# A change to a kernel

A Trainium2 kernel in raw Bass. Each change is traced through the code before it is run; then its result is given, and at the end why.

## The inputs

The reference program's inputs, by name, type and shape:

~~~text
L0_attn_x: float32 [32, 256, 128]
L0_attn_A: float32 [32, 32]
L0_attn_Bm: float32 [32, 32]
L0_attn_C: float32 [128, 32]
L0_attn_D: float32 [128]
L0_attn_W_in: float32 [32, 128]
L0_attn_b_in: float32 [32]
L0_ffn_gate_w: float32 [8, 128]
L0_ffn_gate_b: float32 [8]
L0_ffn_w1: float32 [8, 512, 128]
L0_ffn_b1: float32 [8, 512]
L0_ffn_w2: float32 [8, 128, 512]
L0_ffn_b2: float32 [8, 128]
L1_attn_Wqkv_w: float32 [3072, 128]
L1_attn_Wqkv_b: float32 [3072]
L1_attn_Wo_w: float32 [128, 1024]
L1_attn_Wo_b: float32 [128]
L1_attn_ghost: float32 [16]
L1_ffn_Wq: float32 [128, 128]
L1_ffn_bq: float32 [128]
L1_ffn_Wk: float32 [128, 128]
L1_ffn_bk: float32 [128]
L1_ffn_Wv: float32 [128, 128]
L1_ffn_bv: float32 [128]
L1_ffn_Wo: float32 [128, 128]
L1_ffn_bo: float32 [128]
L1_ffn_ln1_g: float32 [128]
L1_ffn_ln1_b: float32 [128]
L1_ffn_ln2_g: float32 [128]
L1_ffn_ln2_b: float32 [128]
L1_ffn_gate_w: float32 [128, 8]
L1_ffn_gate_b: float32 [8]
L1_ffn_W1: float32 [8, 128, 512]
L1_ffn_b1: float32 [8, 512]
L1_ffn_W2: float32 [8, 512, 128]
L1_ffn_b2: float32 [8, 128]
~~~

## The kernel

This version passes the check below. Parts that the changes do not touch are left out, as marked.

~~~python
from contextlib import ExitStack, contextmanager
import concourse.bass as bass
from concourse import mybir
ALU = mybir.AluOpType
ACT = mybir.ActivationFunctionType
F32 = mybir.dt.float32
BF16 = mybir.dt.bfloat16
I32 = mybir.dt.int32
AX_X = mybir.AxisListType.X
P = 128
BATCH, SEQ, D = 32, 256, 128
TOKENS = BATCH * SEQ
TILES = TOKENS // P
EXPERTS, HIDDEN = 8, 512
HC = HIDDEN // P
SLOTS = 256
EPS = 1e-5
CHUNKS = 4
CT = TILES // CHUNKS
N_STATE = 32
NEG = -1.0e30
NBUF = 4
def expert_tiles(assigned):
    n = assigned // SLOTS + EXPERTS - 1
    return -(-n // NBUF) * NBUF
class Chain:
    def __init__(self, eng, sem):
        self.eng, self.sem, self.n = eng, sem, 0
# ... lines 29 to 32 left out
def over(ap, n, axis):
    a = ap.unsqueeze(axis)
    shape = list(a.shape)
    shape[axis] = n
    return a.to_broadcast(shape)
# ... lines 38 to 41 left out
def clear(nc, t):
    nc.clear_and_free_semaphores(t["semaphores"])
    nc.all_engine_barrier()
    t["semaphores"] = []
def constants(nc, t):
    with semaphore(nc, t, "const_step") as step, nc.Block() as block:
        @block.gpsimd
        def _(pool):
# ... lines 50 to 60 left out
            link(nc.gpsimd.affine_select(out=t["future_k"][:], in_=t["zero_b"][:], compare_op=ALU.is_ge,
                                         fill=NEG, base=0, pattern=[[1, P]], channel_multiplier=-1))
            link(nc.gpsimd.iota(t["rank8"][:], pattern=[[-1, EXPERTS]], base=EXPERTS, channel_multiplier=0,
                                allow_small_or_imprecise_dtypes=True))
            n = t["tile_no"].shape[1]
# ... lines 66 to 72 stand in the diff
        self.step = sem(name + "_dve_step")
        self.centred, self.squared = sem(name + "_centred"), sem(name + "_squared")
        self.summed, self.rooted = sem(name + "_summed"), sem(name + "_rooted")
        self.sq = sb(name + "_sq", [P, CT, D], F32)
        self.mean = sb(name + "_mean", [P, CT], F32)
# ... lines 78 to 80 left out
    def vector(self, link, c, src, out):
# ... lines 82 to 84 left out
        nc.vector.tensor_tensor(out, src, over(self.mean[:], D, 2), ALU.subtract).then_inc(self.centred, 1)
        link.eng.wait_ge(self.squared, c + 1)
        nc.vector.tensor_reduce(self.var[:], self.sq[:], AX_X, ALU.add).then_inc(self.summed, 1)
# ... lines 88 to 90 left out
    def scalar(self, act, c, out, eps):
# ... lines 92 to 97 left out
        nc.scalar.activation(self.std[:], self.var[:], ACT.Sqrt, bias=eps, scale=1.0 / D).then_inc(self.rooted, 1)
# ... lines 99 to 104 left out
def route(nc, dve, link, t, r, n_assign, n_tiles, counted, ready):
    n = n_assign * TILES
    dve.wait_ge(counted, 1)
    flat = lambda x: x[:].rearrange("p t e -> p (t e)")
    ps = lambda x: x[:, 0:n_assign, :].rearrange("p b n -> p (b n)")
    link(nc.vector.tensor_copy(flat(r["total"]), ps(r["ps_total"])))
# ... lines 111 to 120 left out
    link(nc.vector.tensor_tensor_scan(r["last"][:], t["ones"][:, 0:EXPERTS], r["count"][:], 0.0,
                                      ALU.mult, ALU.add))
    link(nc.vector.tensor_tensor(r["base"][:], r["last"][:], r["count"][:], ALU.subtract))
    link(nc.vector.tensor_scalar(r["base"][:], r["base"][:], float(SLOTS), None, ALU.mult))
# ... lines 125 to 127 left out
    link(nc.vector.tensor_copy(r["slot"][:], r["slot_f"][:]))
    link(nc.vector.tensor_tensor(r["ended"][:], over(t["tile_no"][0:1, 0:n_tiles], EXPERTS, 2),
                                 over(r["last"][0:1, :], n_tiles, 1), ALU.is_ge))
# ... lines 131 to 133 left out
def route_counts(nc, pe, t, r, n_assign, counted):
# ... lines 135 to 138 left out
        last = nc.tensor.matmul(r["ps_total"][:, a, :], t["ones"][:], part, start=True, stop=True)
    last.then_inc(counted, 1)
def route_buffers(sb, pb, n_assign, n_tiles, keep, tag):
    n = n_assign * TILES
    return dict(
        keep,
        chosen=sb("chosen" + tag, [P, n, EXPERTS], F32), total=sb("total" + tag, [P, n, EXPERTS], F32),
        upto=sb("upto" + tag, [P, n, EXPERTS], F32), count=sb("count" + tag, [P, EXPERTS], F32),
        count_i=sb("count_i" + tag, [P, EXPERTS], I32), last=sb("last" + tag, [P, EXPERTS], F32),
        base=sb("base" + tag, [P, EXPERTS], F32), slot_f=sb("slot_f" + tag, [P, n], F32),
        ended=sb("ended" + tag, [1, n_tiles, EXPERTS], F32), expert_f=sb("expert_f" + tag, [1, n_tiles], F32),
        ps_rank=pb("ps_rank" + tag, [P, n_assign, 512], F32), ps_total=pb("ps_total" + tag, [P, n_assign, 512], F32))
def layer0_front(nc, t, d):
    with ExitStack() as ctx:
        def sb(name, shape, dt):
            return ctx.enter_context(nc.sbuf_tensor(name, shape, dt))
        def pb(name, shape, dt):
            return ctx.enter_context(nc.psum_tensor(name, shape, dt))
        def sem(name):
            return ctx.enter_context(semaphore(nc, t, name))
        x, xn, s = t["x"], t["xn"], t["s"]
# ... lines 160 to 171 left out
        h = sb("h", [P, 8, SEQ], F32)
        logits = sb("logits", [P, TILES, EXPERTS], F32)
# ... lines 174 to 184 stand in the diff
        step_done, h_ready = sem("step_done"), sem("h_ready")
        s_done, s_ready = sem("s_done"), sem("s_ready")
        g_done, g_ready = sem("g_done"), sem("g_ready")
        chosen_ready, counted, routed = sem("chosen_ready"), sem("counted"), sem("routed")
        dve_step = sem("dve_step")
        GROUPS = TILES // 4
        with nc.Block() as block:
            @block.sync
            def _(sp):
                for c in range(CHUNKS):
                    sp.dma_start(x[:, c * CT:(c + 1) * CT, :],
                                 d["x"].rearrange("(t p) d -> p t d", p=P)[:, c * CT:(c + 1) * CT, :])\
                      .then_inc(x_in[c], 16)
                sp.wait_ge(w_zero, 5)
                for g in range(4):
# ... lines 200 to 203 left out
                    sp.dma_start(cpad[q, g, :], d["CT"]).then_inc(w_in, 16)
                    sp.dma_start(b_in[q, :], d["b_in"]).then_inc(w_in, 16)
                sp.dma_start(win[:], d["W_inT"]).then_inc(w_in, 16)
# ... lines 207 to 232 stand in the diff
                for c in range(CHUNKS):
                    norm.scalar(act, c, xn[:, c * CT:(c + 1) * CT, :], t["eps"][:])
                    for g in range(4 * c, 4 * c + 4):
                        act.wait_ge(tr_done, g + 1)
                        nc.scalar.activation(xnT[:, g * 512:(g + 1) * 512], ps[:, g % 2, :],
                                             ACT.Copy).then_inc(xnT_ready, 1)
# ... lines 239 to 244 left out
                for c in range(4):
                    act.wait_ge(ub_done, c + 1)
                    nc.scalar.activation(hf[:, c * 512:(c + 1) * 512], ps[:, 4 + c % 2, :],
                                         ACT.Copy).then_inc(h0_ready, 1)
                for k in range(7):
                    act.wait_ge(sq_done, k + 1)
                    nc.scalar.activation(pw[:, k + 1, :], ps[:, k % 2, 0:P], ACT.Copy).then_inc(pw_ready, 1)
                    nc.scalar.activation(pwT[:, k + 1, :], ps[:, k % 2, P:2 * P], ACT.Copy).then_inc(pw_ready, 1)
# ... lines 253 to 259 left out
                        last = nc.tensor.transpose(ps[:, g % 2, i * P:(i + 1) * P], xn[:, 4 * g + i, :], t["ident"][:])
# ... lines 261 to 316 left out
            def _(dve):
                link = Chain(dve, dve_step)
                dve.wait_ge(w_zero, 5)
                for c in range(CHUNKS):
# ... lines 321 to 323 left out
                    nc.vector.tensor_copy(best[:, 0:1], t["eps"][:]).then_inc(xn_ready, 1)
                dve.wait_ge(w_in, W_ALL)
                for k in range(8):
                    d_ = 1 << k
                    for c in range(4):
# ... lines 329 to 334 left out
                        nc.vector.tensor_tensor(part, psv, part, ALU.add).then_inc(h_ready, 1)
                for q in range(GROUPS):
                    dve.wait_ge(s_done, q + 1)
                    nc.vector.tensor_tensor(s[:, 4 * q:4 * q + 4, :],
                                            ps[:, 4 + q % 2, :].rearrange("p (i d) -> p i d", d=D),
                                            over(d_bc[:], 4, 1), ALU.add).then_inc(s_ready, 1)
                for q in range(GROUPS):
                    dve.wait_ge(g_done, q + 1)
                    nc.vector.tensor_tensor(logits[:, 4 * q:4 * q + 4, :],
                                            ps[:, q % 2, :].rearrange("p (i d) -> p i d", d=P)[:, :, 0:EXPERTS],
                                            over(gb[:], 4, 1), ALU.add).then_inc(g_ready, 1)
                dve.wait_ge(g_ready, GROUPS)
                dve.wait_ge(xn_ready, CHUNKS)
                first_of(nc, link, r["chosen"][:], logits[:], best[:], r["total"][:], t["rank8"][:], TILES)
                nc.vector.tensor_copy(norm.mean[:, 0:1], t["eps"][:]).then_inc(chosen_ready, 1)
                route(nc, dve, link, t, r, 1, n_tiles, counted, routed)
def wait(eng, sem, value):
    if not isinstance(value, int) or value > 0:
        eng.wait_ge(sem, value)
def loaded(eng, sems, n, j, each=16):
    eng.wait_ge(sems[j], each * (n // NBUF + 1) if isinstance(n, int) else each // NBUF * (n - j) + each)
def experts(nc, t, d, tag, n_tiles, act_fn, expert):
    with ExitStack() as ctx:
        def sb(name, shape, dt):
            return ctx.enter_context(nc.sbuf_tensor(name + tag, shape, dt))
        def pb(name, shape, dt):
            return ctx.enter_context(nc.psum_tensor(name + tag, shape, dt))
        def sem(name):
            return ctx.enter_context(semaphore(nc, t, name + tag))
# ... lines 364 to 372 stand in the diff
        ps_x, ps_h, ps_y = (many(2, pb, n, s, F32) for n, s in (("ps_x", [P, 512]), ("ps_h", [P, 2, 512]),
                                                                ("ps_y", [P, 512])))
# ... lines 375 to 380 stand in the diff
            return not isinstance(n, int) or 0 <= n < n_tiles
        def loop(eng, step):
            for j in range(NBUF):
                step(j, j)
            with eng.Fori(1, groups - 1) as i:
                for j in range(NBUF):
                    step(NBUF * i + j, j)
            for j in range(NBUF):
                step(n_tiles - NBUF + j, j)
        with nc.Block() as block:
            @block.sync
            def _(sp):
                def load(n, j):
# ... lines 394 to 399 stand in the diff
                    wait(sp, y_ready, n - NBUF + 1)
                    sp.dma_start(w[j][:], d["w" + tag][bass.ds(e, 1)].rearrange("o p n -> p (o n)"))\
                      .then_inc(w_in[j], 16)
                for n in range(NBUF):
                    load(n, n)
                for j in range(NBUF):
                    load(NBUF + j, j)
                with sp.Fori(1, groups - 1) as i:
                    for j in range(NBUF):
# ... lines 409 to 421 stand in the diff
                    wait(act, down, n - 1)
                    loaded(act, w_in, n, j)
# ... lines 424 to 437 left out
            def _(dve):
                def turned(n, j):
                    dve.wait_ge(tr_done, n + 1)
                    wait(dve, up_b, n - 1)
                    nc.vector.tensor_copy(xT[j % 2][:], ps_x[j % 2][:, 0:SLOTS]).then_inc(xT_ready, 1)
                def hidden(n, j):
# ... lines 444 to 446 left out
                    for c in (2, 3):
                        ins = nc.vector.tensor_scalar(
                            hid[j % 2][:, c, :], ps_h[j % 2][:, 1, (c - 2) * SLOTS:(c - 1) * SLOTS],
                            w[j][:, B1 + c:B1 + c + 1], 0.0, ALU.add, ALU.max)
# ... lines 451 to 459 stand in the diff
                def step(n, j):
                    if exists(n + 2):
                        turned(n + 2, (j + 2) % NBUF)
# ... lines 463 to 469 left out
                loop(dve, step)
            @block.tensor
            def _(pe):
                def turn(n, j):
# ... lines 474 to 480 stand in the diff
                    loaded(pe, w_in, n, j)
                    for c in range(HC):
# ... lines 483 to 511 left out
def layer0_join(nc, t, d):
    with ExitStack() as ctx:
        def sb(name, shape, dt):
            return ctx.enter_context(nc.sbuf_tensor(name, shape, dt))
        def pb(name, shape, dt):
            return ctx.enter_context(nc.psum_tensor(name, shape, dt))
        def sem(name):
            return ctx.enter_context(semaphore(nc, t, name))
        x, xn, s = t["x"], t["xn"], t["s"]
# ... lines 521 to 524 left out
        got = [sem(f"got{c}") for c in range(CHUNKS)]
        gated, xn_ready = sem("gated"), sem("xn1_ready")
        tr_done, xnT_ready, xnT_out = sem("tr1_done"), sem("xnT1_ready"), [sem(f"xnT_out{i}") for i in range(4)]
        dve_step, x_out = sem("dve1_step"), sem("x_out")
        GROUPS = TILES // 4
# ... lines 530 to 543 stand in the diff
                for c in range(CHUNKS):
                    if c + 1 < CHUNKS:
                        silu(c + 1)
                    norm.scalar(act, c, xn[:, c * CT:(c + 1) * CT, :], t["eps"][:])
                    for q in range(4 * c, 4 * c + 4):
# ... lines 549 to 551 left out
                        nc.scalar.activation(xnT[:, q % 4, :], ps[:, q % 4, :], ACT.Copy).then_inc(xnT_ready, 1)
# ... lines 553 to 559 left out
                        last = nc.tensor.transpose(ps[:, q % 4, i * P:(i + 1) * P], xn[:, 4 * q + i, :], t["ident"][:])
                    last.then_inc(tr_done, 1)
            @block.sync
            def _(sp):
# ... lines 564 to 571 left out
                sp.wait_ge(x_out, 16 * CHUNKS)
            @block.vector
            def _(dve):
                link = Chain(dve, dve_step)
                for c in range(CHUNKS):
# ... lines 577 to 581 left out
                    nc.vector.tensor_copy(norm.mean[:, 0:1], t["eps"][:]).then_inc(xn_ready, 1)
# ... lines 583 to 594 left out
def by_fours(eng, count, step, last=4):
# ... lines 596 to 602 left out
def small_attention(nc, t, d):
    with ExitStack() as ctx:
        def sb(name, shape, dt):
            return ctx.enter_context(nc.sbuf_tensor("f_" + name, shape, dt))
        def pb(name, shape, dt):
            return ctx.enter_context(nc.psum_tensor("f_" + name, shape, dt))
        def sem(name):
            return ctx.enter_context(semaphore(nc, t, "f_" + name))
        def many(n, make, name, *more):
            return [make(f"{name}{b}", *more) for b in range(n)]
        H, T, N = HEADS_B, SEQ, BATCH
# ... lines 614 to 626 left out
        prob = many(2, sb, "prob", [P, 4, 2 * T], F32)
        o = many(2, sb, "o", [P, 4, T], F32)
        rec = sb("rec", [P, 2, H], F32)
        on = sb("on", [P, 2, D], F32)
        onT = sb("onT", [P, T], F32)
        ps_s, ps_t = (many(2, pb, n, [P, 2 * T], F32) for n in ("ps_s", "ps_t"))
# ... lines 633 to 639 left out
        st_done, exp_done, o_done, o_ready = sem("st_done"), sem("exp_done"), sem("o_done"), sem("o_ready")
        oT_done, rec_done, on_ready = sem("oT_done"), sem("rec_done"), sem("on_ready")
        back_done, onT_ready, z_done, z_ready = sem("back_done"), sem("onT_ready"), sem("z_done"), sem("z_ready")
        STACKED = 16 * 2 * len(PAIRS)
        W_ALL, FILLS = 16 * 8, 4 * 3 + 2 * 2
        def exists(m):
            return not isinstance(m, int) or 0 <= m < N
        def stages(m, j):
            return lambda k: (m + k, (j + k) % 4)
        with nc.Block() as block:
# ... lines 650 to 722 left out
            def _(act):
# ... lines 724 to 742 left out
                def turned(q, j):
                    act.wait_ge(mT_done, q + 1)
                    if exists(q - 4):
                        loaded(act, max_in, q - 4, j)
                    nc.scalar.activation(mT[j][:], ps_m[0:3 * H, 0:T], ACT.Copy).then_inc(mT_ready, 1)
# ... lines 748 to 775 left out
            def _(dve):
# ... lines 777 to 800 left out
                def divide(m, r):
                    rows = ps_r[:].rearrange("p (h c) -> p h c", c=32)
                    dve.wait_ge(oT_done, 2 * m + r + 1)
                    wait(dve, on_ready, 2 * m + r - 1)
                    nc.vector.reciprocal(rec[:, r, :], rows[:, :, 8]).then_inc(rec_done, 1)
                    dve.wait_ge(rec_done, 2 * m + r + 1)
                    wait(dve, back_done, m)
                    nc.vector.tensor_tensor(on[:, r, :].rearrange("p (h c) -> p h c", c=8), rows[:, :, 0:8],
                                            over(rec[:, r, :], 8, 2), ALU.mult).then_inc(on_ready, 1)
# ... lines 810 to 912 left out
                        last = nc.tensor.transpose(ps_m[:, r * P:(r + 1) * P], on[:, r, :], t["ident"][:])
# ... lines 914 to 967 left out
def layer1_route(nc, t, d):
    with ExitStack() as ctx:
        def sb(name, shape, dt):
            return ctx.enter_context(nc.sbuf_tensor(name, shape, dt))
        def pb(name, shape, dt):
            return ctx.enter_context(nc.psum_tensor(name, shape, dt))
        def sem(name):
            return ctx.enter_context(semaphore(nc, t, "r1_" + name))
        xn, s = t["xn"], t["s"]
# ... lines 977 to 979 left out
        prob = sb("prob1", [P, TILES, EXPERTS], F32)
        best, total = sb("best1", [P, TILES], F32), sb("total1s", [P, TILES], F32)
        norm = Norm(nc, sem, sb, "n2")
        ps = pb("ps_x1", [P, 2, 512], F32)
        n_tiles = expert_tiles(2 * TOKENS)
        r = route_buffers(sb, pb, 2, n_tiles, dict(slot=t["slot1"], expert=t["expert1"]), "1")
        ps_g = pb("ps_g1", [P, 2, 512], F32)
# ... lines 987 to 993 stand in the diff
            @block.sync
            def _(sp):
# ... lines 996 to 999 left out
                for c in range(CHUNKS):
                    sp.wait_ge(x1_ready, c + 1)
                    sp.dma_start(d["x1_rows"].rearrange("(t p) d -> p t d", p=P)[:, c * CT:(c + 1) * CT, :],
                                 xn[:, c * CT:(c + 1) * CT, :]).then_inc(x1_out, 16)
                sp.wait_ge(x1_out, 16 * CHUNKS)
# ... lines 1005 to 1015 stand in the diff
                    norm.scalar(act, c, s[:, c * CT:(c + 1) * CT, :], t["eps"][:])
                    for q in range(4 * c, 4 * c + 4):
# ... lines 1018 to 1020 left out
                        nc.scalar.activation(xT[:, q % 2, :], ps[:, q % 2, :], ACT.Copy).then_inc(xT_ready, 1)
                act.wait_ge(shifted, 1)
                nc.scalar.activation(prob[:], prob[:], ACT.Exp).then_inc(exp_ready, 1)
            @block.tensor
            def _(pe):
# ... lines 1026 to 1040 left out
                        last = nc.tensor.transpose(ps[:, q % 2, i * P:(i + 1) * P], xn[:, 4 * q + i, :], t["ident"][:])
# ... lines 1042 to 1045 left out
                pe.wait_ge(chosen_ready, 1)
                route_counts(nc, pe, t, r, 2, counted)
            @block.vector
            def _(dve):
# ... lines 1050 to 1069 left out
                nc.vector.tensor_tensor(prob[:], prob[:], over(best[:], EXPERTS, 2), ALU.subtract).then_inc(shifted, 1)
# ... lines 1071 to 1084 left out
                nc.vector.tensor_copy(best[:, 0:1], t["eps"][:]).then_inc(chosen_ready, 1)
                route(nc, dve, link, t, r, 2, n_tiles, counted, routed)
HEADS_A, DH_A = 16, 64
PAIRS_A = HEADS_A // 2
QKV = HEADS_A * DH_A
def causal_attention(nc, t, d):
    with ExitStack() as ctx:
        def sb(name, shape, dt):
            return ctx.enter_context(nc.sbuf_tensor("a_" + name, shape, dt))
        def pb(name, shape, dt):
            return ctx.enter_context(nc.psum_tensor("a_" + name, shape, dt))
        def sem(name):
            return ctx.enter_context(semaphore(nc, t, "a_" + name))
        def many(n, make, name, *more):
            return [make(f"{name}{b}", *more) for b in range(n)]
        T, N, HP = SEQ, BATCH, PAIRS_A
# ... lines 1101 to 1103 left out
        bq, bq_s, bk = sb("bq", [P, HP], F32), sb("bq_s", [P, HP], F32), sb("bk", [P, HP], F32)
        bv, bo = sb("bv", [P, QKV], F32), sb("bo", [P, D], F32)
        ghost = sb("ghost", [P, HEADS_A], F32)
        slab = many(2, sb, "slab", [P, T], F32)
# ... lines 1108 to 1114 stand in the diff
        ps_q, ps_t, ps_o = pb("ps_q", [P, 512], F32), pb("ps_t", [P, 2, 512], F32), pb("ps_o", [P, 512], F32)
        w_in, scaled_bias, slab_in = sem("w_in"), sem("scaled_bias"), many(2, sem, "slab_in")
        qk_done, qk_ready = sem("qk_done"), sem("qk_ready")
# ... lines 1118 to 1125 stand in the diff
            return not isinstance(m, int) or 0 <= m < N
        def ago(m, b, p, k):
            return (m, b, p - k) if p >= k else (m - 1, 1 - b, p - k + HP)
        def loop(eng, pair):
            def step(m, b, more):
                for p in range(HP):
                    pair(m, b, p)
            pipelined(eng, N, step)
            for p in range(OUT + 1):
                pair(N, 0, p)
# ... lines 1136 to 1141 left out
        with nc.Block() as block:
            @block.sync
            def _(sp):
                def load(q, b):
                    wait(sp, qk_done, HP * (q - 1))
                    sp.dma_start(slab[b][:], d["xnT"][:, bass.ds(q * T, T)]).then_inc(slab_in[b], 16)
# ... lines 1148 to 1155 left out
                    if more >= 2:
                        load(m + 2, b)
# ... lines 1158 to 1170 stand in the diff
                    act.wait_ge(qk_done, HP * m + p + 1)
                    wait(act, s_done, HP * m + p - 1)
# ... lines 1173 to 1175 left out
                def exps(m, b, p):
                    act.wait_ge(max_ready, HP * m + p + 1)
                    wait(act, t_done, HP * m + p - 3)
                    wait(act, totalled, HP * m + p - 1)
                    for h in range(2):
                        for q in range(2):
                            cols = slice(q * P, (2 * q + 1) * P)
                            last = nc.scalar.activation(prob[p % 4][:, h, cols], ps_s[p % 2][:, h, cols], ACT.Exp,
# ... lines 1184 to 1189 stand in the diff
                    nc.scalar.activation(o[b][:, p, :], ps_o[:, 0:T], ACT.Copy).then_inc(o_ready, 1)
                act.wait_ge(w_in, W_ALL)
                nc.scalar.activation(bq_s[:], bq[:], ACT.Copy, scale=SC).then_inc(scaled_bias, 1)
                act.wait_ge(scaled_bias, 1)
                queries_keys(0, 0, 0)
                def pair(m, b, p):
                    after, old = (m, b, p + 1) if p + 1 < HP else (m + 1, 1 - b, 0), ago(m, b, p, WEIGH)
                    if exists(after[0]):
# ... lines 1198 to 1203 stand in the diff
            @block.vector
            def _(dve):
                def values(m, b, n):
                    dve.wait_ge(v_done, 4 * m + n + 1)
                    wait(dve, o_done, HP * (m - 1) + 4 * (n // 2 + 1))
                    half, r = n // 2, n % 2
                    cols = slice(half * 512, (half + 1) * 512)
                    nc.vector.tensor_tensor(v[:, r, cols], ps_q[:], bv[:, cols], ALU.add).then_inc(v_ready, 1)
                def maxima(m, b, p):
                    dve.wait_ge(s_done, HP * m + p + 1)
                    wait(dve, exp_ready, HP * m + p - 1)
# ... lines 1215 to 1218 left out
                def invert(m, b, p):
                    dve.wait_ge(exp_ready, HP * m + p + 1)
                    wait(dve, rec_ready, HP * m + p)
# ... lines 1222 to 1233 stand in the diff
                                            ps_q[:, 0:2 * D].rearrange("p (r c) -> p r c", c=D),
                                            over(bo[:], 2, 1), ALU.add).then_inc(z_ready, 1)
# ... lines 1236 to 1253 left out
            def _(pe):
                def slab_wait(m, b):
                    pe.wait_ge(slab_in[b], 16 * ((m - b) // 2 + 1) if isinstance(m, int) else 8 * (m - b) + 16)
# ... lines 1257 to 1266 left out
                def scores(m, b, p):
                    pe.wait_ge(qk_ready, HP * m + p + 1)
                    wait(pe, exp_ready, HP * m + p - 1)
                    for h in range(2):
                        rows, out = slice(64 * h, 64 * h + 64), ps_s[p % 2]
                        for q in range(2):
                            nc.tensor.matmul(out[:, h, q * P:(2 * q + 1) * P], qT[p % 2][rows, q * P:(q + 1) * P],
                                             kT[p % 2][rows, 0:(q + 1) * P], start=True, stop=False)
                            last = nc.tensor.matmul(out[:, h, 2 * q * P:(2 * q + 1) * P], t["ident_b"][:],
                                                    t["future_q"][:], start=False, stop=True)
# ... lines 1277 to 1290 stand in the diff
                    for keys in range(2):
                        for h in range(2):
# ... lines 1293 to 1297 left out
                    last.then_inc(o_done, 1)
                def project_out(m, b):
                    pe.wait_ge(o_ready, HP * m + HP)
# ... lines 1301 to 1304 left out
                    last.then_inc(z_done, 1)
# ... lines 1306 to 1314 left out
                def pair(m, b, p):
                    after, before = (m, b, p + 1) if p + 1 < HP else (m + 1, 1 - b, 0), ago(m, b, p, 1)
                    if exists(m):
                        scores(m, b, p)
                    if exists(after[0]):
# ... lines 1320 to 1324 left out
                        if before[2] == OUT:
                            wait(pe, z_ready, m)
                        project(*after)
                    turned, weighed = ago(m, b, p, TURN), ago(m, b, p, WEIGH)
# ... lines 1329 to 1333 left out
                    if exists(chunk[0]):
                        pe.wait_ge(qk_ready, HP * m + p + 2)
# ... lines 1336 to 1338 left out
                    if p == OUT and exists(m - 1):
                        if exists(after[0]):
                            pe.wait_ge(qk_ready, HP * m + p + 2)
                        project_out(m - 1, 1 - b)
                loop(pe, pair)
def layer1_join(nc, t, d):
    with ExitStack() as ctx:
        def sb(name, shape, dt):
            return ctx.enter_context(nc.sbuf_tensor(name, shape, dt))
        def sem(name):
            return ctx.enter_context(semaphore(nc, t, "j1_" + name))
# ... lines 1350 to 1354 left out
        w_in, x_in, x1_in = sem("w_in"), sem("x_in"), [sem("x1_in0"), sem("x1_in1")]
        got = [sem(f"got{c}") for c in range(CHUNKS)]
        inner, gated, done, out_done = sem("inner"), sem("gated"), sem("done"), sem("out_done")
        dve_step = sem("dve_step")
        def rows(name, c):
            return d[name].rearrange("(t p) d -> p t d", p=P)[:, c * CT:(c + 1) * CT, :]
        with nc.Block() as block:
            @block.sync
            def _(sp):
                for m, n in ((g2, "ln2_g"), (b2, "ln2_b")):
                    sp.dma_start(m[:], d[n].to_broadcast([P, D])).then_inc(w_in, 16)
                for c in range(CHUNKS):
                    sp.dma_start(x[:, c * CT:(c + 1) * CT, :], rows("x_rows", c)).then_inc(x_in, 16)
                for c in range(CHUNKS):
                    if c >= 2:
                        sp.wait_ge(inner, c - 1)
                    sp.dma_start(x1[:, c % 2, :, :], rows("x1_rows", c)).then_inc(x1_in[c % 2], 16)
                for c in range(CHUNKS):
                    sp.wait_ge(done, c + 1)
                    sp.dma_start(rows("out", c), x[:, c * CT:(c + 1) * CT, :]).then_inc(out_done, 16)
# ... lines 1375 to 1386 stand in the diff
                    part = y[0][:, c * CT:(c + 1) * CT, :]
                    norm.scalar(act, c, part, t["eps"][:])
# ... lines 1389 to 1391 left out
            def _(dve):
                link = Chain(dve, dve_step)
                dve.wait_ge(w_in, 32)
# ... lines 1395 to 1401 stand in the diff
                    link(nc.vector.tensor_tensor(y[0][:, q, :], y[0][:, q, :], y[1][:, q, :], ALU.add))
                    norm.vector(link, c, y[0][:, q, :], y[0][:, q, :])
                    link(nc.vector.tensor_tensor(y[0][:, q, :], y[0][:, q, :], over(g2[:], CT, 1), ALU.mult))
                    link(nc.vector.tensor_tensor(y[0][:, q, :], y[0][:, q, :], over(b2[:], CT, 1), ALU.add))
                    dve.wait_ge(x1_in[c % 2], 16 * (c // 2 + 1))
                    nc.vector.tensor_tensor(y[0][:, q, :], y[0][:, q, :], x1[:, c % 2, :, :], ALU.add).then_inc(inner, 1)
                    dve.wait_ge(gated, c + 1)
                    link(nc.vector.tensor_tensor(y[0][:, q, :], y[0][:, q, :], s[:, q, :], ALU.mult))
                    nc.vector.tensor_tensor(x[:, q, :], x[:, q, :], y[0][:, q, :], ALU.add).then_inc(done, 1)
def shared(sb):
    return dict(
        semaphores=[], ident=sb("ident", [P, P], F32), ident_b=sb("ident_b", [P, P], BF16), ones=sb("ones", [P, P], F32),
# ... lines 1414 to 1430 stand in the diff
    with ExitStack() as ctx:
        def sb(name, shape, dt):
# ... lines 1433 to 1440 stand in the diff
                experts(nc, t, d, "0", expert_tiles(TOKENS), ACT.Relu, t["expert0"])
                layer0_join(nc, t, d)
# ... lines 1443 to 1450 stand in the diff
    import numpy as np
    def experts_pack(w1T, w2T, b1, b2):
# ... lines 1453 to 1494 left out
~~~

## The check

Each version is built for the chip and then run in the instruction-level simulator with its race detector on. The run must end, and the outputs must be finite and agree with the reference within bounds. A version can fail by a data race, a semaphore race, a deadlock, NaN or inf, wrong values, a read of memory that it has not written, or a refusal by the build. The simulator fills memory that was never written with NaN and refuses most reads of bytes that still belong to an earlier tile. The race detector takes semaphore waits and drains, with what follows from them, as order. Queue order serves between TensorE's matmuls and transposes, except in the row-tile case below; on another engine it does not order a compute instruction's write after an earlier compute instruction's read, whatever the distance. It also counts as data races, when nothing orders them, two engines on one PSUM bank and 32-partition quadrant, reads included; two matmuls from different row tiles of one tiling mode into one bank and quadrant; and two Pool instructions in which different Q7 cores both read or both write the same 16 partitions, the cores being counted from each operand's start partition. A wait on an engine's compute instruction covers its earlier compute instructions. Most reads of SBUF or PSUM bytes last written under another tensor's name are refused, padding included.

## Change 1, to the kernel above

~~~diff
--- before.py
+++ after.py
@@ -66,7 +66,7 @@
             link(nc.gpsimd.iota(t["tile_no"][:], pattern=[[1, n]], base=0, channel_multiplier=0,
                                 allow_small_or_imprecise_dtypes=True))
             link(nc.gpsimd.memset(t["eps"][:], EPS))
-            link(nc.gpsimd.memset(t["zeros"][:], 0.0))
+            link(nc.gpsimd.memset(t["zero_i"][:], 0))
 class Norm:
     def __init__(self, nc, sem, sb, name):
         self.nc = nc
@@ -174,11 +174,15 @@
         best = sb("best", [P, TILES], F32)
         norm = Norm(nc, sem, sb, "n0")
         ps = pb("ps", [P, 6, 512], F32)
+        PAD = 8
+        pad = [sb(f"pad{b}", [P, PAD, D + 1], F32) for b in range(2)]
+        pads = [(name, q, rows + q * P) for name, rows in (("rows0", TOKENS), ("rows1", 2 * TOKENS))
+                for q in range(0, 2 * expert_tiles(rows), PAD)]
         n_tiles = expert_tiles(TOKENS)
         r = route_buffers(sb, pb, 1, n_tiles, dict(slot=t["slot0"], expert=t["expert0"]), "0")
         x_in = [sem(f"x_in{c}") for c in range(CHUNKS)]
         w_in, w_zero = sem("w_in"), sem("w_zero")
-        zeroed, scattered = sem("zeroed"), sem("scattered")
+        placed, pad_made, padded, scattered = sem("placed"), sem("pad_made"), sem("padded"), sem("scattered")
         xn_ready, tr_done, xnT_ready = sem("xn_ready"), sem("tr_done"), sem("xnT_ready")
         u_done, u_ready, ub_done, h0_ready = sem("u_done"), sem("u_ready"), sem("ub_done"), sem("h0_ready")
         sq_done, pw_ready = sem("sq_done"), sem("pw_ready")
@@ -207,26 +211,32 @@
                 sp.dma_start(gw[:, 0:EXPERTS], d["gate0T"]).then_inc(w_in, 16)
                 sp.dma_start(gb[:], d["gate0_b"].to_broadcast([P, EXPERTS])).then_inc(w_in, 16)
                 sp.dma_start(d_bc[:], d["D"].to_broadcast([P, D])).then_inc(w_in, 16)
-                n = 0
-                for name, tiles in (("rows0", n_tiles), ("rows1", expert_tiles(2 * TOKENS))):
-                    out = d[name].rearrange("(q p) d -> p q d", p=P)
-                    for q in range(0, 2 * tiles, 4):
-                        sp.dma_start(out[:, q:q + 4, :],
-                                     t["zeros"][:].rearrange("p (q d) -> p q d", d=D)).then_inc(zeroed, 16)
-                        n += 16
-                t["n_zeroed"] = n
-                sp.wait_ge(zeroed, n)
+                for n, (name, q, place) in enumerate(pads):
+                    sp.wait_ge(pad_made, n + 1)
+                    sp.dma_start(d[name].rearrange("(q p) d -> p q d", p=P)[:, q:q + PAD, :], pad[n % 2][:])\
+                      .then_inc(padded, 16)
+                sp.wait_ge(padded, 16 * len(pads))
             W_ALL = 16 * 24
             @block.gpsimd
             def _(pool):
                 for m in (bd, bdT, cpad, gw):
                     nc.gpsimd.memset(m[:], 0.0).then_inc(w_zero, 1)
                 nc.gpsimd.memset(norm.mean[:], 0.0).then_inc(w_zero, 1)
+                nc.gpsimd.iota(t["row"][:, :, D].bitcast(I32), pattern=[[P, TILES]], base=0, channel_multiplier=1)\
+                    .then_inc(placed, 1)
+                for b in range(2):
+                    nc.gpsimd.memset(pad[b][:], 0.0).then_inc(placed, 1)
+                pool.wait_ge(placed, 3)
+                for n, (name, q, place) in enumerate(pads):
+                    if n >= 2:
+                        pool.wait_ge(padded, 16 * (n - 1))
+                    nc.gpsimd.iota(pad[n % 2][:, :, D].bitcast(I32), pattern=[[P, PAD]], base=place,
+                                   channel_multiplier=1).then_inc(pad_made, 1)
                 pool.wait_ge(routed, 1)
-                pool.wait_ge(zeroed, t["n_zeroed"])
+                pool.wait_ge(padded, 16 * len(pads))
                 for i in range(TILES):
                     pool.indirect_dma_start(d["rows0"], bass.IndirectOffsetOnAxis(t["slot0"][:, i:i + 1], 0),
-                                            xn[:, i, :], None).then_inc(scattered, 16)
+                                            t["row"][:, i, :], None).then_inc(scattered, 16)
                 pool.wait_ge(scattered, 16 * TILES)
             @block.scalar
             def _(act):
@@ -364,9 +374,11 @@
         def many(n, make, name, *more):
             return [make(f"{name}{b}_", *more) for b in range(n)]
         rows, outs = d["rows" + tag], d["outs" + tag]
+        ROW = D + 1
         B1, B2 = 2 * HIDDEN, 2 * HIDDEN + HC
         w = many(NBUF, sb, "w", [P, B2 + D], F32)
-        xr = many(NBUF, sb, "xr", [P, 2, D], F32)
+        xr = many(NBUF, sb, "xr", [P, 2, ROW], F32)
+        places = many(NBUF, sb, "places", [P, 2], I32)
         y = many(NBUF, sb, "y", [P, 2, D], F32)
         xT = many(2, sb, "xT", [P, SLOTS], F32)
         hid = many(2, sb, "hid", [P, HC, SLOTS], F32)
@@ -375,6 +387,7 @@
         w_in, x_in, stored = many(NBUF, sem, "w_in"), many(NBUF, sem, "x_in"), many(NBUF, sem, "stored")
         tr_done, xT_ready, up_a, up_b = sem("tr_done"), sem("xT_ready"), sem("up_a"), sem("up_b")
         hid_a, hid_b, down, y_ready = sem("hid_a"), sem("hid_b"), sem("down"), sem("y_ready")
+        places_ready = sem("places_ready")
         relu = act_fn == ACT.Relu
         groups = n_tiles // NBUF
         def exists(n):
@@ -394,6 +407,7 @@
                     if not exists(n):
                         return
                     wait(sp, tr_done, n - NBUF + 1)
+                    wait(sp, places_ready, n - NBUF + 1)
                     sp.dma_start(xr[j][:], rows.rearrange("(n r p) d -> n p r d", p=P, r=2)[bass.ds(n, 1)]
                                  .rearrange("o p r d -> p (o r) d")).then_inc(x_in[j], 16)
                     e = sp.value_load(expert[0:1, bass.ds(n, 1)], min_val=0, max_val=EXPERTS - 1)
@@ -409,13 +423,24 @@
                         load(NBUF * i + NBUF + j, j)
             @block.gpsimd
             def _(pool):
+                def place(n, j):
+                    loaded(pool, x_in, n, j)
+                    if exists(n - NBUF):
+                        loaded(pool, stored, n - NBUF, j, 32)
+                    nc.gpsimd.tensor_tensor(places[j][:], xr[j][:, :, D].bitcast(I32), t["zero_i"][:], ALU.add)\
+                        .then_inc(places_ready, 1)
                 def store(n, j):
+                    pool.wait_ge(places_ready, n + 1)
                     pool.wait_ge(y_ready, n + 1)
-                    pool.dma_start(outs.rearrange("(n r p) d -> n p r d", p=P, r=2)[bass.ds(n, 1)]
-                                   .rearrange("o p r d -> p (o r) d"), y[j][:]).then_inc(stored[j], 16)
+                    if exists(n + 1):
+                        place(n + 1, (j + 1) % NBUF)
+                    for r in range(2):
+                        pool.indirect_dma_start(outs, bass.IndirectOffsetOnAxis(places[j][:, r:r + 1], 0),
+                                                y[j][:, r, :], None).then_inc(stored[j], 16)
+                place(0, 0)
                 loop(pool, store)
                 for j in range(NBUF):
-                    pool.wait_ge(stored[j], 16 * groups)
+                    pool.wait_ge(stored[j], 32 * groups)
             @block.scalar
             def _(act):
                 def hidden(n, j):
@@ -451,9 +476,8 @@
                     ins.then_inc(hid_b, 1)
                 def output(n, j):
                     dve.wait_ge(down, n + 1)
-                    before = n - NBUF
-                    if not isinstance(n, int) or before >= 0:
-                        loaded(dve, stored, before, j)
+                    if exists(n - NBUF):
+                        loaded(dve, stored, n - NBUF, j, 32)
                     loaded(dve, w_in, n, j)
                     nc.vector.tensor_tensor(y[j][:], ps_y[j % 2][:, 0:2 * D].rearrange("p (r d) -> p r d", d=D),
                                             over(w[j][:, B2:B2 + D], 2, 1), ALU.add).then_inc(y_ready, 1)
@@ -474,7 +498,7 @@
                     loaded(pe, x_in, n, j)
                     wait(pe, xT_ready, n - 1)
                     for r in range(2):
-                        last = nc.tensor.transpose(ps_x[j % 2][:, r * P:(r + 1) * P], xr[j][:, r, :], t["ident"][:])
+                        last = nc.tensor.transpose(ps_x[j % 2][:, r * P:(r + 1) * P], xr[j][:, r, 0:D], t["ident"][:])
                     last.then_inc(tr_done, 1)
                 def up(n, j):
                     pe.wait_ge(xT_ready, n + 1)
@@ -530,14 +554,14 @@
         with nc.Block() as block:
             @block.gpsimd
             def _(pool):
-                for i in range(TILES):
-                    pool.indirect_dma_start(g[:, i, :], None, d["outs0"],
-                                            bass.IndirectOffsetOnAxis(t["slot0"][:, i:i + 1], 0))\
-                        .then_inc(got[i // CT], 16)
+                for c in range(CHUNKS):
+                    pool.dma_start(g[:, c * CT:(c + 1) * CT, :],
+                                   d["outs0"][0:TOKENS, :].rearrange("(t p) d -> p t d", p=P)[:, c * CT:(c + 1) * CT, :])\
+                        .then_inc(got[c], 16)
             @block.scalar
             def _(act):
                 def silu(c):
-                    act.wait_ge(got[c], 16 * CT)
+                    act.wait_ge(got[c], 16)
                     nc.scalar.activation(g[:, c * CT:(c + 1) * CT, :], g[:, c * CT:(c + 1) * CT, :],
                                          ACT.Silu).then_inc(gated, 1)
                 silu(0)
@@ -987,7 +1011,7 @@
         w_in, w_zero, x1_ready, x1_out = sem("w_in"), sem("w_zero"), sem("x1_ready"), sem("x1_out")
         tr_done, xT_ready, g_done, g_ready = sem("tr_done"), sem("xT_ready"), sem("g_done"), sem("g_ready")
         shifted, exp_ready = sem("shifted"), sem("exp_ready")
-        chosen_ready, counted, routed, scattered = sem("chosen"), sem("counted"), sem("routed"), sem("scattered")
+        chosen_ready, counted, routed = sem("chosen"), sem("counted"), sem("routed")
         dve_step = sem("dve_step")
         GROUPS = TILES // 4
         with nc.Block() as block:
@@ -1005,11 +1029,6 @@
             @block.gpsimd
             def _(pool):
                 nc.gpsimd.memset(gw[:], 0.0).then_inc(w_zero, 1)
-                pool.wait_ge(routed, 1)
-                for i in range(2 * TILES):
-                    pool.indirect_dma_start(d["rows1"], bass.IndirectOffsetOnAxis(t["slot1"][:, i:i + 1], 0),
-                                            xn[:, i % TILES, :], None).then_inc(scattered, 16)
-                pool.wait_ge(scattered, 16 * 2 * TILES)
             @block.scalar
             def _(act):
                 for c in range(CHUNKS):
@@ -1108,7 +1127,7 @@
         qT, kT = many(2, sb, "qT", [P, T], F32), many(2, sb, "kT", [P, T], F32)
         v = sb("v", [P, 2, QKV], F32)
         nmax, sums = many(2, sb, "nmax", [P, 2, 2], F32), many(2, sb, "sums", [P, 2, 2], F32)
-        total, rec = sb("total", [P, 2, 2], F32), many(2, sb, "rec", [P, 2, 2], F32)
+        total, rec = sb("total", [P, 2, 2], F32), sb("rec", [P, 2, 2], F32)
         prob, probT = many(4, sb, "prob", [P, 2, 3 * P], F32), many(2, sb, "probT", [P, 2, 3 * P], F32)
         o = many(2, sb, "o", [P, HP, T], F32)
         ps_s = many(2, pb, "ps_s", [P, 2, 512], F32)
@@ -1118,8 +1137,9 @@
         v_done, v_ready = sem("v_done"), sem("v_ready")
         s_done, max_ready, exp_ready = sem("s_done"), sem("max_ready"), sem("exp_ready")
         totalled, rec_ready, divided = sem("totalled"), sem("rec_ready"), sem("divided")
-        t_done, probT_ready, o_done, o_ready = sem("t_done"), sem("probT_ready"), sem("o_done"), sem("o_ready")
-        z_done, z_ready = sem("z_done"), sem("z_ready")
+        t_done, o_done, o_ready = sem("t_done"), sem("o_done"), sem("o_ready")
+        probT_act, probT_dve = sem("probT_act"), sem("probT_dve")
+        z_done, z_ready, scattered, placed = sem("z_done"), sem("z_ready"), sem("scattered"), sem("placed")
         W_ALL = 16 * 7
         TURN, WEIGH, OUT = 2, 3, 4
         def exists(m):
@@ -1158,13 +1178,17 @@
                 pipelined(sp, N, step)
             @block.gpsimd
             def _(pool):
-                def divide(m, b, p):
-                    pool.wait_ge(rec_ready, HP * m + p + 1)
-                    for q in range(2):
-                        cols = prob[p % 4][:, :, q * P:(2 * q + 1) * P]
-                        last = nc.gpsimd.tensor_tensor(cols, cols, over(rec[p % 2][:, q, :], (q + 1) * P, 2), ALU.mult)
-                    last.then_inc(divided, 1)
-                loop(pool, lambda m, b, p: divide(m, b, p) if exists(m) else None)
+                for a in range(2):
+                    if a:
+                        pool.wait_ge(scattered, 16 * TILES)
+                        nc.gpsimd.iota(t["row"][:, :, D].bitcast(I32), pattern=[[P, TILES]], base=TOKENS,
+                                       channel_multiplier=1).then_inc(placed, 1)
+                        pool.wait_ge(placed, 1)
+                    for i in range(TILES):
+                        slot = t["slot1"][:, a * TILES + i:a * TILES + i + 1]
+                        pool.indirect_dma_start(d["rows1"], bass.IndirectOffsetOnAxis(slot, 0), t["row"][:, i, :], None)\
+                            .then_inc(scattered, 16)
+                pool.wait_ge(scattered, 32 * TILES)
             @block.scalar
             def _(act):
                 def queries_keys(m, b, p):
@@ -1184,6 +1208,10 @@
                                                         bias=nmax[p % 2][:, q, h:h + 1],
                                                         accum_out=sums[p % 2][:, q, h:h + 1])
                     last.then_inc(exp_ready, 1)
+                def turned(m, b, p):
+                    act.wait_ge(t_done, HP * m + p + 1)
+                    wait(act, o_done, HP * m + p - 1)
+                    nc.scalar.activation(probT[p % 2][:, 1, :], ps_t[:, 1, 0:3 * P], ACT.Copy).then_inc(probT_act, 1)
                 def take(m, b, p):
                     act.wait_ge(o_done, HP * m + p + 1)
                     wait(act, z_done, m - 1)
@@ -1198,6 +1226,9 @@
                         queries_keys(*after)
                     if exists(m):
                         exps(m, b, p)
+                    turn = ago(m, b, p, TURN)
+                    if exists(turn[0]):
+                        turned(*turn)
                     if exists(old[0]):
                         take(*old)
                 loop(act, pair)
@@ -1222,12 +1253,17 @@
                     nc.vector.tensor_tensor(total[:], sums[p % 2][:], over(ghost[:, 2 * p:2 * p + 2], 2, 1),
                                             ALU.add).then_inc(totalled, 1)
                     dve.wait_ge(totalled, HP * m + p + 1)
-                    wait(dve, divided, HP * m + p - 1)
-                    nc.vector.reciprocal(rec[p % 2][:], total[:]).then_inc(rec_ready, 1)
+                    wait(dve, divided, HP * m + p)
+                    nc.vector.reciprocal(rec[:], total[:]).then_inc(rec_ready, 1)
+                    dve.wait_ge(rec_ready, HP * m + p + 1)
+                    for q in range(2):
+                        cols = prob[p % 4][:, :, q * P:(2 * q + 1) * P]
+                        last = nc.vector.tensor_tensor(cols, cols, over(rec[:, q, :], (q + 1) * P, 2), ALU.mult)
+                    last.then_inc(divided, 1)
                 def turned(m, b, p):
                     dve.wait_ge(t_done, HP * m + p + 1)
                     wait(dve, o_done, HP * m + p - 1)
-                    nc.vector.tensor_copy(probT[p % 2][:], ps_t[:, :, 0:3 * P]).then_inc(probT_ready, 1)
+                    nc.vector.tensor_copy(probT[p % 2][:, 0, :], ps_t[:, 0, 0:3 * P]).then_inc(probT_dve, 1)
                 def output(m):
                     dve.wait_ge(z_done, m + 1)
                     nc.vector.tensor_tensor(t["s"][:, bass.ds(2 * m, 2), :],
@@ -1277,14 +1313,16 @@
                     last.then_inc(s_done, 1)
                 def turn(m, b, p):
                     pe.wait_ge(divided, HP * m + p + 1)
-                    wait(pe, probT_ready, HP * m + p)
+                    wait(pe, probT_act, HP * m + p)
+                    wait(pe, probT_dve, HP * m + p)
                     for h in range(2):
                         for n in range(3):
                             cols = slice(n * P, (n + 1) * P)
                             last = nc.tensor.transpose(ps_t[:, h, cols], prob[p % 4][:, h, cols], t["ident"][:])
                     last.then_inc(t_done, 1)
                 def weigh(m, b, p):
-                    pe.wait_ge(probT_ready, HP * m + p + 1)
+                    pe.wait_ge(probT_act, HP * m + p + 1)
+                    pe.wait_ge(probT_dve, HP * m + p + 1)
                     if p % 4 == 0:
                         pe.wait_ge(v_ready, 4 * m + 2 + p // 2)
                     wait(pe, o_ready, HP * m + p)
@@ -1375,12 +1413,12 @@
                 sp.wait_ge(out_done, 16 * CHUNKS)
             @block.gpsimd
             def _(pool):
-                for i in range(TILES):
+                for c in range(CHUNKS):
                     for a in range(2):
-                        n = a * TILES + i
-                        pool.indirect_dma_start(y[a][:, i, :], None, d["outs1"],
-                                                bass.IndirectOffsetOnAxis(t["slot1"][:, n:n + 1], 0))\
-                            .then_inc(got[i // CT], 16)
+                        pool.dma_start(y[a][:, c * CT:(c + 1) * CT, :],
+                                       d["outs1"][a * TOKENS:(a + 1) * TOKENS, :]
+                                       .rearrange("(t p) d -> p t d", p=P)[:, c * CT:(c + 1) * CT, :])\
+                            .then_inc(got[c], 16)
             @block.scalar
             def _(act):
                 for c in range(CHUNKS):
@@ -1395,7 +1433,7 @@
                 dve.wait_ge(x_in, 16 * CHUNKS)
                 for c in range(CHUNKS):
                     q = slice(c * CT, (c + 1) * CT)
-                    dve.wait_ge(got[c], 32 * CT)
+                    dve.wait_ge(got[c], 32)
                     for a in range(2):
                         weight = t["weight1"][:, a * TILES + c * CT:a * TILES + (c + 1) * CT]
                         link(nc.vector.tensor_tensor(y[a][:, q, :], y[a][:, q, :], over(weight, D, 2), ALU.mult))
@@ -1414,17 +1452,17 @@
         before=sb("before", [P, P], F32), zero_b=sb("zero_b", [P, P], BF16),
         future_q=sb("future_q", [P, P], BF16), future_k=sb("future_k", [P, P], BF16),
         rank8=sb("rank8", [P, EXPERTS], F32), tile_no=sb("tile_no", [1, expert_tiles(2 * TOKENS)], F32),
-        eps=sb("eps", [P, 1], F32), zeros=sb("zeros", [P, 4 * D], F32),
+        eps=sb("eps", [P, 1], F32), zero_i=sb("zero_i", [P, 2], I32),
         slot0=sb("slot0", [P, TILES], I32), expert0=sb("expert0", [1, expert_tiles(TOKENS)], I32),
         slot1=sb("slot1", [P, 2 * TILES], I32), expert1=sb("expert1", [1, expert_tiles(2 * TOKENS)], I32),
         weight1=sb("weight1", [P, 2 * TILES], F32), s=sb("s", [P, TILES, D], F32))
 def program(nc, d):
     def dram(name, *shape):
         d[name] = nc.dram_tensor("scratch_" + name, shape, F32, kind="Internal").ap()
-    dram("rows0", expert_tiles(TOKENS) * SLOTS, D)
-    dram("outs0", expert_tiles(TOKENS) * SLOTS, D)
-    dram("rows1", expert_tiles(2 * TOKENS) * SLOTS, D)
-    dram("outs1", expert_tiles(2 * TOKENS) * SLOTS, D)
+    for tag, rows in (("0", TOKENS), ("1", 2 * TOKENS)):
+        slots = expert_tiles(rows) * SLOTS
+        dram("rows" + tag, slots, D + 1)
+        dram("outs" + tag, rows + slots, D)
     dram("xnT", D, TOKENS)
     dram("x_rows", TOKENS, D)
     dram("x1_rows", TOKENS, D)
@@ -1433,8 +1471,8 @@
             return ctx.enter_context(nc.sbuf_tensor(name, shape, dt))
         t = shared(sb)
         constants(nc, t)
-        with nc.sbuf_tensor("xn", [P, TILES, D], F32) as xn:
-            t["xn"] = xn
+        with nc.sbuf_tensor("row", [P, TILES, D + 1], F32) as row:
+            t["row"], t["xn"] = row, row[:, :, 0:D]
             with nc.sbuf_tensor("x", [P, TILES, D], F32) as x:
                 t["x"] = x
                 layer0_front(nc, t, d)
@@ -1443,8 +1481,8 @@
                 clear(nc, t)
             small_attention(nc, t, d)
             layer1_route(nc, t, d)
-        causal_attention(nc, t, d)
-        clear(nc, t)
+            causal_attention(nc, t, d)
+            clear(nc, t)
         experts(nc, t, d, "1", expert_tiles(2 * TOKENS), ACT.Gelu, t["expert1"])
         layer1_join(nc, t, d)
 def layout(i):
~~~

### Trace

1. Hunks in order.
- constants: `zeros` becomes `zero_i`, [P,2] I32, by memset.
- layer0_front: new `pad0`/`pad1` [P,8,129]; list `pads`; semaphores `placed`, `pad_made`, `padded`.
- front sync and gpsimd: the zeroing DMAs become padding DMAs fed by Pool iotas; the scatter source becomes `t["row"][:, i, :]`.
- experts: `xr` widened to 129, `places`, `places_ready`, indirect stores, `stored` counted by 32, transpose on `0:D`.
- layer0_join: four plain loads, `got[c]` at 16.
- layer1_route: scatter removed. causal_attention: scatter added, divide moved to DVE, single `rec`, `probT` copied by two engines.
- layer1_join: plain loads, `got[c]` at 32.
- shared/program: DRAM shapes, `row` holding `xn`, longer life for `row`.

2. Padding shapes. expert_tiles(8192) = 32+7 = 39, rounded to 40; expert_tiles(16384) = 64+7 = 71, rounded to 72. The q ranges are 0..79 and 0..143 by 8, so 10+18 = 28 pads, no remainder. The last one has q=136, place = 16384+17408 = 33792, and its last index is 33792+7*128+127 = 34815. `outs1` has 16384+18432 = 34816 rows, so every index is in bounds. Padding indices start at `rows`, so they never meet a token's place.

3. Pool side of the padding, first trips. `memset(pad[b])` twice and the `row` iota give placed=3, and `pool.wait_ge(placed, 3)` orders the iotas after them.
- n=0: iota into pad0, pad_made=1.
- n=1: iota into pad1, pad_made=2, with no wait on `padded`.
- n=2: `pool.wait_ge(padded, 16 * (n - 1))`, that is 16, then iota into pad0.

SP: `sp.wait_ge(pad_made, n + 1)`. DMA 0 goes after pad_made 1, DMA 1 after pad_made 2, both `.then_inc(padded, 16)`. Nothing makes SP wait for DMA 0 before it issues DMA 1.

4. Question: does padded >= 16 mean that DMA 0 has finished reading pad0? Both DMAs can be in flight when Pool sits at that wait, since pad_made 2 comes before it. The Trainium skill's DMA page says that completion is not FIFO per issuing engine, that each of up to 16 engines posts its own +1, and that two DMAs in flight sharing one semaphore can let a wait pass before the earlier one has landed. DMA 1's increments can thus supply some of the 16. Even if each DMA added 16 at once, DMA 1 alone could meet the wait. The wait can be met by different increments, and the iota for n=2 would rewrite the index column of pad0 under DMA 0.

5. Middle trip, n=10: the wait is 144, meaning DMAs 0..8. DMA 9 was allowed by pad_made 10, issued at n=9, so it may be in flight with DMA 8. The same holds at the last trip, n=27, wait 432: DMAs 25 and 26. Is there another guard? The only Pool wait in the loop is on `padded`, and SP waits on `pad_made` alone until `sp.wait_ge(padded, 16 * len(pads))`. No line closes this. The final wait of 448 is sound, since it needs every increment.

6. Row column. `t["row"][:, :, D].bitcast(I32)` is written before placed=3; `xn` is columns 0..127, disjoint bytes. The scatter follows `routed`, which lies behind the norm chunks through `dve.wait_ge(xn_ready, CHUNKS)`, and behind padded 448. Source and destination rows are both 129 wide.

7. experts, place and store. place(0,0) waits x_in[0] at 16. store(0,0): places_ready 1, y_ready 1, place(1,1), two scatters on stored[0]. store(3,3) calls place(4,0), which waits stored[0] at 32*(0//4+1) = 32. In the loop, n=4i+j gives 8*(n-NBUF-j)+32 = 32i, every earlier store. At store(39,3), exists(40) is false. Only two DMAs share stored[j] before each full wait: the next pair follows y_ready, which is after DVE's own wait on it. The two waits want full counts, so the step 4 pattern is absent. End: 32*10 = 320 for ten groups.

8. The load of xr[j] waits `places_ready, n - NBUF + 1` as well as tr_done, covering both readers. The Pool add is int32 in and out throughout; the GPSIMD page gives an exact integer add for that form. `zero_i` is written in constants before its use. place(n+1) needs load n+1, which needs places_ready n-2, already given: no cycle.

9. Joins. The plain loads read outs rows 0..TOKENS-1, which the scatters write by token index. got[c] in layer 1 takes 2 DMAs and waits 32, a full count. In layer 0, one DMA and 16.

10. Causal scatter. a=0 issues 64 DMAs, then waits 1024, the full total, so rewriting the column with base TOKENS is ordered; `placed` 1 is awaited before reading it. The final wait is 2048. `xn` is alive, as causal_attention moved inside the `row` block. No other increment of `scattered` exists.

11. Divide on DVE. `wait(dve, divided, HP*m+p)` protects single `rec` from the previous multiply; rec_ready is awaited before the multiply. probT: ACT copies ps_t half 1 (a bank) and DVE half 0 (the other bank), so no bank meets two engines. turn waits on both halves at HP*m+p and weigh on both at +1; each writer waits o_done for p-2. The ACT order exps, turned, take: turned needs t_done of p-2, given by PE after divided of p-2. No cycle is visible; parts of the PE pair function are left out.

12. Weighing. The fault met first is in layer0_front: `padded` is shared by two in-flight DMAs while Pool waits on an intermediate count. It is a property of the waits on every schedule and comes before any later phase. A data race on pad0 is its consequence, but the detector should name the ambiguous semaphore wait. The forecast is a semaphore race at the first `pool.wait_ge(padded, 16)`.

Verdict before the run: it fails with a semaphore race (chance of passing: 8 in 100).

### Result

The version failed with a semaphore race.

~~~text
SemaphoreRace: Pool (I-197) waits for semaphore $114 padded >= 16, which can be met by SP (I-127) (incremented it to 16) and also by SP (I-129) (incremented it to 32): on hardware the wait may pass after either.
~~~

## Trying a fix

Step 4 found it: Pool's padded >= 16 is its wait at n=2, and SP's two increments, to 16 and 32, are DMAs 0 and 1, both possibly in flight. One semaphore per pad buffer makes each counted total belong to that buffer alone.

~~~diff
--- before.py
+++ after.py
@@ -183,5 +183,6 @@
         x_in = [sem(f"x_in{c}") for c in range(CHUNKS)]
         w_in, w_zero = sem("w_in"), sem("w_zero")
-        placed, pad_made, padded, scattered = sem("placed"), sem("pad_made"), sem("padded"), sem("scattered")
+        placed, pad_made, scattered = sem("placed"), sem("pad_made"), sem("scattered")
+        padded = [sem(f"padded{b}") for b in range(2)]
         xn_ready, tr_done, xnT_ready = sem("xn_ready"), sem("tr_done"), sem("xnT_ready")
         u_done, u_ready, ub_done, h0_ready = sem("u_done"), sem("u_ready"), sem("ub_done"), sem("h0_ready")
@@ -215,6 +216,7 @@
                     sp.wait_ge(pad_made, n + 1)
                     sp.dma_start(d[name].rearrange("(q p) d -> p q d", p=P)[:, q:q + PAD, :], pad[n % 2][:])\
-                      .then_inc(padded, 16)
-                sp.wait_ge(padded, 16 * len(pads))
+                      .then_inc(padded[n % 2], 16)
+                for b in range(2):
+                    sp.wait_ge(padded[b], 8 * len(pads))
             W_ALL = 16 * 24
             @block.gpsimd
@@ -230,9 +232,10 @@
                 for n, (name, q, place) in enumerate(pads):
                     if n >= 2:
-                        pool.wait_ge(padded, 16 * (n - 1))
+                        pool.wait_ge(padded[n % 2], 16 * (n // 2))
                     nc.gpsimd.iota(pad[n % 2][:, :, D].bitcast(I32), pattern=[[P, PAD]], base=place,
                                    channel_multiplier=1).then_inc(pad_made, 1)
                 pool.wait_ge(routed, 1)
-                pool.wait_ge(padded, 16 * len(pads))
+                for b in range(2):
+                    pool.wait_ge(padded[b], 8 * len(pads))
                 for i in range(TILES):
                     pool.indirect_dma_start(d["rows0"], bass.IndirectOffsetOnAxis(t["slot0"][:, i:i + 1], 0),
~~~

At n, 16 * (n // 2) counts every earlier DMA from that buffer, and the next one needs pad_made from the iota behind this wait, so no other increment can meet it. With 28 pads each semaphore ends at 224, which both final waits require. One semaphore more is needed, likely within the limit. The main risk is a later fault that this early stop hid, in the rewritten attention or the indirect stores. Chance of passing: 77 in 100.

The patched version passed the check.

The run confirms that one semaphore for each pad buffer removes the reported race and that no other fault shows in the check; the patched version was not run on a chip. The patch cures the fault and gives up nothing of the change: both buffers can still be in flight, and SP keeps its end wait, now 224 on each semaphore. The printed lines show no other place to mend. Both end waits changed together.

## Why change 1 failed

The rule that decides the case: an increment that a wait for at least a count did not count races with it when the wait can also be met by it in place of a counted one and it is ordered neither after the wait nor after the increments counted. The race message applies it here.

The passing kernel also shared one semaphore, `zeroed`, over its DMAs, but waited only for its total, and no printed line of its DMA loop rewrote `zeros`.

On a chip the early overwrite is real by that page. Visible damage is not run. One refill ahead, the wrong places still lie past the tokens and inside `outs0`. From two refills ahead, DMA 8 would carry 18432, past the last row of `outs0`.

The trace in hindsight. Step 4 decided it, and step 5 rightly finds no other guard.

Step 5 is false in one number: "the last trip, n=27, wait 432". The code gives 16 * (27 - 1) = 416, the sum of DMAs 0 to 25. The pair it names, 25 and 26, is right.

Step 9 is false for layer 1, where it says that the plain loads read "outs rows 0..TOKENS-1". There the loads take `d["outs1"][a * TOKENS:(a + 1) * TOKENS, :]` for both a, so rows 0 to 2*TOKENS-1. Its counts are right.

The first result settles only the doubt about `padded`. Apart from that range, the patched version clears the readings of steps 7 to 11 as far as the check sees, since the patch leaves those lines alone. Step 11 rested partly on left-out lines of the PE pair function, as it says.

To carry over. At each wait for less than the total of a semaphore, check that every increment that the wait does not count is ordered after the wait or after the increments that it counts. A wait for the total has no uncounted increment. One semaphore per buffer, with the next DMA issued only behind the wait, orders it after the wait.
